# A change to a kernel

A Trainium2 kernel in raw Bass. Each change is traced through the code before it is run; then its result is given, and at the end why.

## The inputs

The reference program's inputs, by name, type and shape:

~~~text
x: float32 [64, 64, 128]
ctx_512: float32 [64, 64, 64]
itok_BxS2xS_0_7: int32 [64, 64, 64]
L0_attn_W_in: float32 [128, 256]
L0_attn_conv_x_w: float32 [128, 1, 4]
L0_attn_conv_x_b: float32 [128]
L0_attn_conv_z_w: float32 [128, 1, 4]
L0_attn_conv_z_b: float32 [128]
L0_attn_W_q: float32 [128, 96]
L0_attn_W_k: float32 [128, 96]
L0_attn_W_v: float32 [128, 192]
L0_attn_W_g: float32 [128, 192]
L0_attn_W_gk: float32 [128, 4]
L0_attn_W_b: float32 [128, 4]
L0_attn_b_b: float32 [4]
L0_attn_A_log: float32 [4]
L0_attn_dt_bias: float32 [4]
L0_attn_g_norm_w: float32 [48]
L0_attn_W_so: float32 [192, 128]
L0_attn_W_out: float32 [256, 128]
L0_xattn_ln1_g: float32 [128]
L0_xattn_ln1_b: float32 [128]
L0_xattn_ln2_g: float32 [128]
L0_xattn_ln2_b: float32 [128]
L0_xattn_a1_wq: float32 [16, 128, 32]
L0_xattn_a1_wk: float32 [16, 128, 32]
L0_xattn_a1_wv: float32 [16, 128, 32]
L0_xattn_a1_li1_w: float32 [512, 128]
L0_xattn_a1_li1_b: float32 [128]
L0_xattn_a1_lnx_g: float32 [128]
L0_xattn_a1_lnx_b: float32 [128]
L0_xattn_a1_lny_g: float32 [128]
L0_xattn_a1_lny_b: float32 [128]
L0_xattn_a1_ln3_g: float32 [128]
L0_xattn_a1_ln3_b: float32 [128]
L0_xattn_a1_li2_w: float32 [128, 512]
L0_xattn_a1_li2_b: float32 [512]
L0_xattn_a1_li3_w: float32 [512, 128]
L0_xattn_a1_li3_b: float32 [128]
L0_xattn_a2_wq: float32 [16, 128, 32]
L0_xattn_a2_wk: float32 [16, 64, 32]
L0_xattn_a2_wv: float32 [16, 64, 32]
L0_xattn_a2_li1_w: float32 [512, 128]
L0_xattn_a2_li1_b: float32 [128]
L0_xattn_a2_lnx_g: float32 [128]
L0_xattn_a2_lnx_b: float32 [128]
L0_xattn_a2_lny_g: float32 [64]
L0_xattn_a2_lny_b: float32 [64]
L0_xattn_a2_ln3_g: float32 [128]
L0_xattn_a2_ln3_b: float32 [128]
L0_xattn_a2_li2_w: float32 [128, 512]
L0_xattn_a2_li2_b: float32 [512]
L0_xattn_a2_li3_w: float32 [512, 128]
L0_xattn_a2_li3_b: float32 [128]
L0_ffn_in_proj_w: float32 [384, 128]
L0_ffn_in_proj_b: float32 [384]
L0_ffn_out_w: float32 [128, 128]
L0_ffn_out_b: float32 [128]
L0_ffn_gate_w: float32 [8, 128]
L0_ffn_gate_b: float32 [8]
L0_ffn_w1: float32 [8, 512, 128]
L0_ffn_b1: float32 [8, 512]
L0_ffn_w2: float32 [8, 128, 512]
L0_ffn_b2: float32 [8, 128]
L0_ffn_ln1_g: float32 [128]
L0_ffn_ln1_b: float32 [128]
L0_ffn_ln2_g: float32 [128]
L0_ffn_ln2_b: float32 [128]
L1_attn_w_qkv: float32 [128, 384]
L1_attn_w_out: float32 [128, 128]
L1_attn_b_out: float32 [128]
L1_xattn_proj_in: float32 [8, 256, 128]
L1_xattn_proj_out: float32 [8, 128, 256]
L1_ffn_Wg: float32 [128, 8]
L1_ffn_W1: float32 [8, 128, 512]
L1_ffn_b1: float32 [8, 512]
L1_ffn_W2: float32 [8, 512, 128]
L1_ffn_b2: float32 [8, 128]
~~~

## The kernel

This version passes the check below. Parts that the changes do not touch are left out, as marked.

~~~python
from contextlib import ExitStack
import numpy as np
import concourse.bass as bass
from concourse import mybir
F32 = mybir.dt.float32
I32 = mybir.dt.int32
ALU = mybir.AluOpType
ACT = mybir.ActivationFunctionType
AX = mybir.AxisListType.X
EPS = 1e-5
NEG = -1e30
NT = 2
W = 128 * NT
NB = 2 * NT
NG = 32 // NT
NS = 4
NP = 8 // NS
def delay(a, b):
    return 60 if a == b else 260 if b == "pe" else 200 if a == "pe" else 140
TL = 1
class Op:
    def __init__(self, eng, fn, waits, sem, ns):
        self.eng, self.fn, self.waits, self.sem, self.ns = eng, fn, waits, sem, ns
        self.used = False
        self.n = None
        self.t = None
class Queues:
    ENG = ("pe", "act", "dve", "pool", "sp")
    def __init__(self):
        self.q = {e: [] for e in self.ENG}
        self.part = {}
        self.slot = -1
    def put(self, eng, fn, *waits, sem=None, ns=150, table=None):
        flat = []
        def add(w):
            if w is None:
                return
            if isinstance(w, Op):
                w.used = True
                flat.append(w)
            else:
                for x in w:
                    add(x)
        add(waits)
        op = Op(eng, fn, flat, sem, ns)
        op.table = table
        self.part.setdefault((eng, self.slot), []).append(op)
        return op
    def merge(self):
# ... lines 50 to 54 left out
        while left:
            best = None
            for k, ops in self.part.items():
                if at[k] == len(ops):
                    continue
                if k not in ready:
                    t = 0.0
                    for w in ops[at[k]].waits:
                        if w.t is None:
                            t = None
                            break
                        t = max(t, w.t + delay(w.eng, k[0]))
                    if t is None:
                        continue
                    ready[k] = t
                start = max(clock[k[0]], ready[k])
                if best is None or (start, ready[k]) < best[0]:
                    best = ((start, ready[k]), k)
            (start, _), k = best
# ... lines 74 to 76 left out
            left -= 1
            if op.table is not None and op.table != table:
                table = op.table
                start += 1283
# ... lines 81 to 83 left out
    def number(self):
        for e in self.ENG:
            n = 0
            for op in self.q[e]:
                if op.sem is None and op.used:
                    n += 1
                    op.n = n
    def emit(self, eng, handle, sems):
        seen = {}
        for op in self.q[eng]:
            need = {}
            for w in op.waits:
                key = w.eng if w.sem is None else w.sem
                val = w.n if w.sem is None else 16
                if need.get(key, 0) < val:
                    need[key] = val
            for key, val in need.items():
                if seen.get(key, 0) < val:
                    seen[key] = val
                    handle.wait_ge(sems[key], val)
            ins = op.fn(handle)
            if op.sem is not None:
                ins.then_inc(sems[op.sem], 16)
            elif op.used:
                ins.then_inc(sems[eng], 1)
def columns(parts):
    at, out = 0, {}
    for name, n in parts:
        out[name] = (at, n)
        at += n
    return out, at
CST, CST_N = columns([
    ("ident", 128), ("le", 128), ("sl", 128), ("nm0", 128), ("nm1", 128), ("nm2", 128), ("nm3", 128), ("nn", 128),
    ("laterT", 64), ("causal", 64), ("m32", 4), ("m8", 16), ("m24", 4), ("tri", 64), ("half", 1), ("one", 1), ("eids", 8),
])
COL, COL_N = columns([
    ("cxw", 4), ("cxb", 1), ("czw", 4), ("czb", 1),
    ("a1_xg", 1), ("a1_xb", 1), ("a1_yg", 1), ("a1_yb", 1), ("a1_3g", 1), ("a1_3b", 1), ("a1_li2b", 4),
    ("a2_xg", 1), ("a2_xb", 1), ("a2_yg", 1), ("a2_yb", 1), ("a2_3g", 1), ("a2_3b", 1), ("a2_li2b", 4),
    ("ipb", 2), ("f_b1", 32), ("g_b1", 32), ("f_b2", 128), ("g_b2", 128),
])
ROW, ROW_N = columns([
    ("ln1g", 128), ("ln1b", 128), ("a1_li1b", 128), ("a1_li3b", 128), ("ln2g", 128), ("ln2b", 128),
    ("a2_li1b", 128), ("a2_li3b", 128), ("vb", 128), ("outb", 128), ("f1g", 128), ("f1b", 128), ("f2g", 128), ("f2b", 128),
    ("bout", 128), ("gnw", 48), ("dtb", 8), ("alog", 4), ("gateb", 8),
])
WA, WA_N = columns([
    ("win", 256), ("wtm", 584), ("wso", 256), ("wout", 256),
    ("a1_wq", 512), ("a1_wk", 512), ("a1_wv", 512), ("a1_li1", 512), ("a1_li2", 512), ("a1_li3", 512),
    ("a2_wq", 512), ("a2_wk", 512), ("a2_wv", 512), ("a2_li1", 512), ("a2_li2", 512), ("a2_li3", 512),
])
WS, WS_N = columns([("ip", 384), ("fo", 128), ("fg", 8), ("qkv", 384), ("lo", 128), ("wg", 8)])
WM_N = 8192
WX_N = 4096
def build(nc, x, ctx, itok, cst, col, row, wa, ws, wf, wx, wl, out):
    Q = Queues()
    put = Q.put
    es = ExitStack()
    with es:
        def sb(name, cols, dt=F32):
            return es.enter_context(nc.sbuf_tensor(name, [128, cols], dt))
        X = sb("X", 32 * 128)
# ... lines 146 to 151 left out
        EA = sb("EA", 4)
        AR_N = 35200
        AR = sb("AR", AR_N)
        PS = es.enter_context(nc.psum_tensor("PS", [128, 8, 512], F32))
        names = list(Queues.ENG)
        dma_names = []
        def c(name, a=0, b=None):
            o, n = CST[name]
            return Cs[:, o + a:o + (n if b is None else b)]
        def cl(name, j=0):
            o, n = COL[name]
            return Cl[:, o + j:o + j + 1]
        def rw(name):
            o, n = ROW[name]
            return Rw[:, o:o + n]
        def w_a(name):
            o, n = WA[name]
            return R0[:, o:o + n]
        def w_s(name):
            o, n = WS[name]
            return Wsm[:, o:o + n]
        ID = c("ident")
        def dma(dst, src, *waits):
            name = f"d{len(dma_names)}"
            dma_names.append(name)
            return put("sp", lambda e: e.dma_start(dst, src), *waits, sem=name)
        def cost(eng, o):
            n = 1
            for d in o.shape[1:]:
                n *= d
            return {"act": 100 + 0.8 * n, "dve": 70 + 1.04 * n, "pool": 60 + 2.2 * n, "pools": 100 + 4.0 * n, "pow": 180 * n}[eng]
        def mm(o, l, r, start, stop, *w):
            return put("pe", lambda e: e.matmul(o, l, r, start=start, stop=stop), *w, ns=1.75 * max(int(np.prod(r.shape[1:])), 64))
        def tr(o, i, *w):
            n = i.shape[0]
            return put("pe", lambda e: e.transpose(o, i, ID[0:n, 0:n]), *w, ns=107)
        def act(o, i, f, *w, bias=0.0, scale=1.0):
            return put("act", lambda e: e.activation(o, i, f, bias=bias, scale=scale), *w, ns=cost("act", o) + (60 if not isinstance(scale, float) else 0),
                       table=f if f in (ACT.Exp, ACT.Silu, ACT.Gelu, ACT.Ln) else None)
        def tt(eng, o, a, b, op, *w):
            return put(eng, lambda e: e.tensor_tensor(o, a, b, op), *w, ns=cost("pow" if op == ALU.pow else eng, o))
        def ts(eng, o, a, s1, s2, op0, op1, *w):
            if op1 is None:
                return put(eng, lambda e: e.tensor_scalar(o, a, s1, None, op0), *w, ns=cost("pools" if eng == "pool" else eng, o))
            return put(eng, lambda e: e.tensor_scalar(o, a, s1, s2, op0, op1), *w, ns=cost("pools" if eng == "pool" else eng, o))
        def stt(o, a, s, b, op0, op1, *w):
            return put("dve", lambda e: e.scalar_tensor_tensor(out=o, in0=a, scalar=s, in1=b, op0=op0, op1=op1), *w, ns=cost("dve", o))
        def red(o, a, op, *w):
            return put("dve", lambda e: e.tensor_reduce(o, a, AX, op), *w, ns=cost("dve", a))
        def cp(eng, o, a, *w):
            if eng == "act":
                return act(o, a, ACT.Copy, *w)
            return put(eng, lambda e: e.tensor_copy(o, a), *w, ns=cost(eng, o))
        def bc(ap, dim, n):
            return ap.unsqueeze(dim).broadcast_to(list(ap.shape[:dim]) + [n] + list(ap.shape[dim:]))
        class Slot:
            def __init__(self, i):
                self.i = i
                self.turn = 0
                self.free = [[] for _ in range(NP)]
                self.end = []
                self.base, self.size = 0, 0
                self.at = 0
            def one(self):
                b = self.turn % NP
                self.turn += 1
                return b, PS[:, NP * self.i + b, :], self.free[b]
            def two(self):
                if self.turn % 2:
                    self.turn += 1
                b = self.turn % NP
                self.turn += 2
                p = NP * self.i + b
                return b, PS[:, p:p + 2, :].rearrange("p a n -> p (a n)"), self.free[b] + self.free[b + 1]
            def read(self, b, tok, n=1):
                for j in range(n):
                    self.free[b + j] = [tok] if isinstance(tok, Op) else list(tok)
            def reset(self):
                self.at = self.base
            def buf(self, n):
                a = self.at
                self.at += n
                assert self.at <= self.base + self.size, (self.at - self.base, self.size)
                return AR[:, a:a + n]
# ... lines 236 to 247 left out
        def stats(src, n, st, mv, rs, *w):
            last = []
            for t in range(n):
                a = put("dve", lambda e, t=t: e.bn_stats(st[:, t, :], src[:, t, :]), *w)
                last.append(a)
            ag = [put("dve", lambda e, t=t: e.bn_aggr(mv[:, t, :], st[:, t, :]), last[t]) for t in range(n)]
            a = ts("dve", rs, mv[:, :, 1], EPS, None, ALU.add, None, ag)
            half = c("half").broadcast_to([128, n])
            b = tt("pool", rs, rs, half, ALU.pow, a, t_cst)
            return ag[-1], b
        def norm(dst, src, n, mv, rs, *w, eng="dve"):
            return [ts(eng, dst[:, t, :], src[:, t, :], mv[:, t, 0:1], rs[:, t:t + 1], ALU.subtract, ALU.mult, *w)
                    for t in range(n)]
        def v3(ap, a):
            return ap.rearrange("p (a b) -> p a b", a=a)
        def flip(s, src, waits, outs):
# ... lines 264 to 266 left out
            for t in range(NT):
                last = tr(ps[0:n, 128 * t:128 * t + 128], src[:, t, :], fr, waits[t] if len(waits) == NT else waits, t_cst)
            done = []
            for eng, o, sc, bi, w in outs:
                if sc is None:
                    done.append(cp(eng, o, ps[0:n, :], last, w))
                elif eng == "act":
                    done.append(act(o, ps[0:n, :], ACT.Identity, last, w, t_col, done[-1:], bias=bi, scale=sc))
                else:
                    done.append(ts(eng, o, ps[0:n, :], sc, bi, ALU.mult, ALU.add, last, w, t_col, done[-1:]))
            s.read(b, done)
            return done
        class Small:
            def __init__(self, s):
                self.st = v3(s.buf(6 * NT), NT)
                self.mv = v3(s.buf(2 * NT), NT)
                self.rs = s.buf(NT)
        def quads(s, D, project, tail, qm, kF, V, v_done, B, oT, scale, mode):
            NA = 2 * NB
            qv = qm.rearrange("p (b j s) -> p b j s", b=NB, j=4)
            P, mx, sm, PT = B["P"], B["mx"], B["sm"], B["PT"]
            P3 = P.rearrange("p (a t) -> p a t", t=64)
            def scores(tok):
                b, S, fr = s.one()
                for i in range(NB):
                    for j in range(4):
                        p, h = j // 2, 64 * (j % 2)
                        last = mm(S[h:h + 64, p * W + i * 64:p * W + i * 64 + 64], qv[:, i, j, :],
                                  kF[:, 64 * i:64 * i + 64], True, True, fr, tok)
                B["qm_free"] = [last]
                return b, S, last
            nxt = scores(project(0))
            yield
            done = []
            for g in range(4):
                b, S, last = nxt
                S3 = S.rearrange("p (a t) -> p a t", t=64)
                if mode == "causal":
                    a = tt("dve", P3, S3, bc(c("causal"), 1, NA), ALU.add, last, B["P_free"])
                    s.read(b, a)
                    m = red(mx, P3, ALU.max, a, B["mx_free"])
                    a = tt("dve", P3, P3, bc(mx, 2, 64), ALU.subtract, m)
                else:
                    m = red(mx, S3, ALU.max, last, B["mx_free"])
                    a = tt("dve", P3, S3, bc(mx, 2, 64), ALU.subtract, m, B["P_free"])
                    s.read(b, a)
                B["mx_free"] = [a]
                e = act(P, P, ACT.Exp, a, scale=scale)
                yield
                if g < 3:
                    tok = project(g + 1)
                r = red(sm, P3, ALU.add, e, B["sm_free"])
                r = put("dve", lambda e_: e_.reciprocal(sm, sm), r, ns=119)
                yield
                b, T, fr = s.one()
                for i in range(NB):
                    last = tr(T[:, 128 * i:128 * i + 128], P[:, 128 * i:128 * i + 128], fr, e)
                B["P_free"] = [last, r]
                if mode == "later":
                    t0 = tt("dve", v3(PT, NA), v3(T, NA), bc(c("laterT"), 1, NA), ALU.mult, last, B["PT_free"])
                else:
                    t0 = cp("act", PT, T, last, B["PT_free"])
                s.read(b, t0)
                yield
                b, O, fr = s.one()
                for p in range(2):
                    for i in range(NT):
                        col0 = (i * 2 + p) * 4 * D
                        last = mm(O[:, col0:col0 + 4 * D], PT[:, p * W + i * 128:p * W + i * 128 + 128],
                                  V[:, i, :, (4 * g + 2 * p) * D:(4 * g + 2 * p + 2) * D], True, True, fr, t0, v_done)
                B["PT_free"] = [last]
                if g < 3:
                    nxt = scores(tok)
                h0 = 0 if D == 32 else 4 * g
                part = []
                for be in range(2):
                    for pi in range(2):
                        i0 = O[64 * pi:64 * pi + 64, 0:8 * NT * D].rearrange(
                            "p (i a e h d) -> p i a e h d", i=NT, a=2, e=2, h=2)[:, :, :, be, pi, :]
                        o0 = oT[64 * be:64 * be + 64, :, :].rearrange(
                            "p i (h d) -> p i h d", d=D)[:, :, h0 + pi:h0 + pi + 3:2, :]
                        r0 = sm[64 * pi:64 * pi + 64, :].rearrange("p (a i e) -> p i a e", a=2, i=NT)[:, :, :, be]
                        part.append(tt("dve", o0, i0, bc(r0, 3, D), ALU.mult, last, r, B["oT_free"]))
                s.read(b, part)
                B["sm_free"] = part
                B["o_done"] = part
                done += part
                if tail is not None:
                    tail(g)
                yield
            B["o_done"] = done
        def zero_half(V, *w):
            return [put("dve", lambda h, e=e: h.memset(V[64 * e:64 * e + 64, :, 1 - e, :], 0.0), *w, ns=500) for e in range(2)]
        def attn_bufs(s):
            return {"P": s.buf(2 * W), "mx": s.buf(2 * NB), "sm": s.buf(2 * NB), "PT": s.buf(2 * W),
                    "P_free": [], "mx_free": [], "sm_free": [], "PT_free": [], "qm_free": [], "oT_free": []}
        def mha(s, pf, xin, xin_done, xb, B, U, mode, ystuff):
            sm = U["small"]
            zx, zy = U["zx"], U["zy"]
            ag, rs = stats(xin, NT, sm.st, sm.mv, sm.rs, xin_done)
            yield
            nz = norm(U["z"], xin, NT, sm.mv, sm.rs, ag, rs)
            t_xb = tt("pool", xb, xin, bc(rw(pf + "_li1b"), 1, NT), ALU.add, xin_done, t_row, U["xb_free"])
            yield
            outs = [("act", zx, cl(pf + "_xg"), cl(pf + "_xb"), U["z_free"])]
            if ystuff is None:
                outs.append(("dve", zy, cl(pf + "_yg"), cl(pf + "_yb"), U["z_free"]))
            d = flip(s, U["z"], nz, outs)
            t_zx = d[0]
            if ystuff is None:
                t_zy = d[1]
                KY = 128
            else:
                yT, t_y = ystuff
                t_zy = flip(s, yT, t_y, [("act", zy[0:64, :], cl(pf + "_yg")[0:64], cl(pf + "_yb")[0:64], U["z_free"])])[0]
                KY = 64
            yield
            V = U["V"]
            v_done = []
            for t in range(NT):
                b, ps, fr = s.one()
                m = mm(ps, zy[0:KY, 128 * t:128 * t + 128], w_a(pf + "_wv")[0:KY, :], True, True, fr, t_zy, t_wa1)
                eng = "act" if t % 2 else "dve"
                part = [cp(eng, V[64 * e:64 * e + 64, t, e, :], ps[64 * e:64 * e + 64, :], m) for e in range(2)]
                v_done += part
                s.read(b, part)
            yield
            oF_done = []
            oT = U["oT"]
            def project(g):
                b, ps, fr = s.one()
                ps = ps[:, 0:W]
                m = mm(ps, w_a(pf + "_wq")[:, 128 * g:128 * g + 128], zx, True, True, fr, t_zx, t_wa1)
                qv = U["qm"].rearrange("p (b j s) -> p b j s", b=NB, j=4)
                q_done = []
                for j in range(4):
                    i0 = ps.rearrange("p (b s) -> p b s", b=NB)
                    if g % 2:
                        q_done.append(act(qv[:, :, j, :], i0, ACT.Copy, m, B["qm_free"], scale=c("m32", j, j + 1)))
                    else:
                        q_done.append(ts("dve", qv[:, :, j, :], i0, c("m32", j, j + 1), None, ALU.mult, None, m, B["qm_free"]))
                s.read(b, q_done)
                b, ps, fr = s.one()
                ps = ps[:, 0:W]
                m = mm(ps, w_a(pf + "_wk")[0:KY, 128 * g:128 * g + 128], zy[0:KY, :], True, True, fr, t_zy)
                k_done = cp("act", U["kF"], ps, m, B["qm_free"])
                s.read(b, k_done)
                return q_done, k_done
            def tail(g):
                b, ps, fr = s.one()
                for t in range(NT):
                    m = tr(ps[:, 128 * t:128 * t + 128], oT[:, t, :], fr, B["o_done"])
                B["oT_free"] = [m]
                oF_done.append(cp("act", U["oF"][:, W * g:W * g + W], ps[:, 0:W], m))
                s.read(b, oF_done[-1])
            yield from quads(s, 32, project, tail, U["qm"], U["kF"], V, [v_done, U["vz"]], B, oT, 32 ** -0.5, mode)
            b, ps, fr = s.one()
            for t in range(NT):
                for g in range(4):
                    m = mm(ps[:, 128 * t:128 * t + 128], U["oF"][:, W * g + 128 * t:W * g + 128 * t + 128],
                           w_a(pf + "_li1")[:, 128 * g:128 * g + 128], g == 0, g == 3, fr, oF_done)
            yield
# ... lines 429 to 438 left out
            yield
            h = U["oF"]
            h_done = []
            for f in range(4):
# ... lines 443 to 455 left out
        def delta(s, G):
# ... lines 457 to 460 left out
            xF = s.buf(W)
            pad = [v3(s.buf(NB * 68), NB) for _ in range(2)]
            cv = [s.buf(W) for _ in range(2)]
            qk = v3(s.buf(NT * 288), NT)
# ... lines 465 to 470 left out
            AT = [s.buf(512) for _ in range(TL)]
            MT = [s.buf(512) for _ in range(TL)]
            XX = [s.buf(512) for _ in range(TL)]
            XT = [s.buf(512) for _ in range(TL)]
            PP = [s.buf(512) for _ in range(TL)]
            ET = [s.buf(512) for _ in range(TL)]
            UU = [s.buf(192) for _ in range(TL)]
            RR = [s.buf(192) for _ in range(TL)]
            o = v3(s.buf(NT * 192), NT)
            sq = o
            sq_o = v3(km[:, 0:192 * NT], NT)
            oF = kq
            yF = cv[0]
            xi = Xv[:, NT * G:NT * G + NT, :]
# ... lines 485 to 495 left out
            for i in range(2):
                b, ps, fr = s.one()
                ps = ps[:, 0:W]
                m = mm(ps, w_a("win")[:, 128 * i:128 * i + 128], xF, True, True, fr, t_xF, t_wa0)
                ev = cp("act", pad[i][:, :, 1:65], ps.rearrange("p (b s) -> p b s", b=NB), m)
                s.read(b, ev)
                wn, bn = ("cxw", "cxb") if i == 0 else ("czw", "czb")
                o3 = v3(cv[i], NB)
                a = ts("dve", o3, pad[i][:, :, 0:64], cl(wn, 0), cl(bn), ALU.mult, ALU.add, ev, z0, t_col)
                for j in range(1, 4):
# ... lines 506 to 574 left out
            for half in range(NT // TL):
                tl = list(range(TL * half, TL * half + TL))
                T = {}
                for i, t in enumerate(tl):
                    GR = v3(PP[i], 4)
# ... lines 580 to 609 left out
                for lv in range(1, 4):
# ... lines 611 to 621 left out
                    for i, t in enumerate(tl):
# ... lines 623 to 630 left out
                        if lv < 3:
# ... lines 632 to 634 left out
                            for h in range(4):
                                m = tr(ps[:, 128 * h:128 * h + 128], XX[i][:, 128 * h:128 * h + 128], fr, T["x", i])
                            T["xt", i] = cp("act", XT[i], ps, m)
                            s.read(b, T["xt", i])
                        else:
# ... lines 640 to 645 left out
                for it in range(4):
                    for i, t in enumerate(tl):
                        src = bv[:, t, :] if it == 0 else RR[i]
                        b, ps, fr = s.one()
                        for h in range(4):
                            m = mm(ps[:, 48 * h:48 * h + 48], XT[i][:, 128 * h:128 * h + 128], src[:, 48 * h:48 * h + 48],
                                   True, True, fr, T["r", i], T["xt", i])
                        T["u", i] = cp("act", UU[i], ps[:, 0:192], m, ufree if it == 0 else T["um", i])
                        s.read(b, T["u", i])
                        T["rm", i] = m
# ... lines 656 to 667 left out
                for i, t in enumerate(tl):
                    b, ps, fr = s.one()
                    for h in range(4):
                        m = mm(ps[:, 48 * h:48 * h + 48], MT[i][:, 128 * h:128 * h + 128], UU[i][:, 48 * h:48 * h + 48],
                               True, True, fr, T["u", i], T["mm", i])
                    o_done.append(cp("act", o[:, t, :], ps[:, 0:192], m))
                    s.read(b, o_done[-1])
                ufree = list(o_done)
                yield
            a = tt("pool", sq_o, o, o, ALU.mult, o_done, t_kb)
            a = red(v3(rn[:, 0:4 * NT], NT), sq_o.rearrange("p t (h d) -> p t h d", d=48), ALU.add, a, t_kb)
            a = ts("dve", rn[:, 0:4 * NT], rn[:, 0:4 * NT], 1.0 / 48, EPS, ALU.mult, ALU.add, a)
            a = tt("pool", rn[:, 0:4 * NT], rn[:, 0:4 * NT], c("half").broadcast_to([128, 4 * NT]), ALU.pow, a)
            yield
            o16 = o.rearrange("p t (h d) -> p (t h) d", d=48)
# ... lines 683 to 687 left out
            for t in range(NT):
                m = tr(ps[:, 128 * t:128 * t + 128], o[:, t, 0:128], fr, a)
            f0 = cp("act", oF[:, 0:W], ps[:, 0:W], m)
            s.read(b, f0)
            b, ps, fr = s.one()
            for t in range(NT):
                m = tr(ps[0:64, 128 * t:128 * t + 128], o[:, t, 128:192], fr, a)
            f1 = cp("act", oF[0:64, W:2 * W], ps[0:64, 0:W], m)
            s.read(b, f1)
            yield
            b, ps, fr = s.one()
            ps = ps[:, 0:W]
            mm(ps, w_a("wso")[:, 0:128], oF[:, 0:W], True, False, fr, f0)
            m = mm(ps, w_a("wso")[0:64, 128:256], oF[0:64, W:2 * W], False, True, f1)
            y = cp("act", yF, ps, m, e_vg, e_qk)
            s.read(b, y)
            yield
# ... lines 705 to 707 left out
                m = mm(ps[:, 128 * t:128 * t + 128], cv[1][:, 128 * t:128 * t + 128], w_a("wout")[:, 128:256], False, True, s_done)
            a = tt("dve", xi, v3(ps[:, 0:W], NT), xi, ALU.add, m)
            s.read(b, a)
            xw[G] = [a]
            s.end = [a]
            yield
        def xattn(s, G):
            s.reset()
            end = s.end
            sm = Small(s)
            sm2 = Small(s)
            x1 = v3(s.buf(W), NT)
            x3 = v3(s.buf(W), NT)
            eT = v3(s.buf(64 * NT), NT)
            U = {"small": sm, "z": v3(s.buf(W), NT), "zx": s.buf(W), "zy": s.buf(W), "V": s.buf(1024 * NT).rearrange("p (t e n) -> p t e n", t=NT, e=2),
                 "qm": s.buf(4 * W), "kF": s.buf(W), "oT": v3(s.buf(W), NT), "oF": s.buf(4 * W),
                 "xo": v3(s.buf(W), NT), "z_free": [], "xb_free": [], "xo_free": []}
            xb = v3(s.buf(W), NT)
            B = attn_bufs(s)
            vz = zero_half(U["V"], end)
            xi = Xv[:, NT * G:NT * G + NT, :]
            t_e = dma(eT, ctx[W * G:W * (G + 1), :].rearrange("(t p) d -> p t d", p=128), end)
            ag, rs = stats(xi, NT, sm.st, sm.mv, sm.rs, xw[G], end)
            r2 = s.buf(NT)
            a = tt("pool", r2, sm.rs, sm.rs, ALU.mult, rs, end)
            a = tt("pool", r2, r2, sm.mv[:, :, 1], ALU.mult, a)
            a = ts("pool", r2, r2, EPS, None, ALU.add, None, a)
            a = tt("pool", r2, r2, c("half").broadcast_to([128, NT]), ALU.pow, a)
            a = tt("pool", sm.rs, sm.rs, r2, ALU.mult, a)
            yield
            nz = norm(x1, xi, NT, sm.mv, sm.rs, ag, a)
# ... lines 739 to 742 left out
            yield
            U["vz"] = vz
            yield from mha(s, "a1", x1, a, xb, B, U, "later", None)
            b, ps, m, t_r = U["res"]
# ... lines 747 to 762 left out
        def small_attn(s, src, src_done, wqkv, qb, kb, vb, mode, waits, N):
            qF, kF, V, qm, oT, B = N["qF"], N["kF"], N["V"], N["qm"], N["oT"], N["B"]
            b, ps, fr = s.one()
            ps = ps[:, 0:W]
            m = mm(ps, wqkv[:, 0:128], src, True, True, fr, src_done, waits)
            if qb is None:
                tq = cp("act", qF, ps, m)
            else:
                tq = act(qF, ps, ACT.Identity, m, bias=qb)
            s.read(b, tq)
            b, ps, fr = s.one()
            ps = ps[:, 0:W]
            m = mm(ps, wqkv[:, 128:256], src, True, True, fr, src_done)
            if kb is None:
                tk = cp("dve", kF, ps, m)
            else:
                tk = ts("dve", kF, ps, kb, None, ALU.add, None, m)
            s.read(b, tk)
            yield
            b, ps, fr = s.one()
            for t in range(NT):
                m = mm(ps[:, 128 * t:128 * t + 128], src[:, 128 * t:128 * t + 128], wqkv[:, 256:384], True, True, fr)
            tv = []
            for e in range(2):
                r = slice(64 * e, 64 * e + 64)
                if vb is None:
                    tv.append(cp("act", V[r, :, e, :], v3(ps[r, 0:W], NT), m))
                else:
                    tv.append(tt("dve", V[r, :, e, :], v3(ps[r, 0:W], NT), bc(vb[r], 1, NT), ALU.add, m))
            s.read(b, tv)
            tv = tv + N["vz"]
            yield
            def project(g):
                qv = qm.rearrange("p (b j s) -> p b j s", b=NB, j=4)
                qd = []
                for j in range(4):
                    i0 = qF.rearrange("p (b s) -> p b s", b=NB)
                    mk = c("m8", 4 * g + j, 4 * g + j + 1)
                    if j < 3:
                        qd.append(act(qv[:, :, j, :], i0, ACT.Copy, tq, B["qm_free"], scale=mk))
                    else:
                        qd.append(ts("dve", qv[:, :, j, :], i0, mk, None, ALU.mult, None, tq, B["qm_free"]))
                return qd, tk
            yield from quads(s, 8, project, None, qm, kF, V, tv, B, oT, N["scale"], mode)
            done = B["o_done"]
            b, ps, fr = s.one()
            for t in range(NT):
                m = tr(ps[:, 128 * t:128 * t + 128], oT[:, t, :], fr, done)
            N["o"] = (b, ps, m)
            yield
        def small_bufs(s, scale):
            V = s.buf(2 * W).rearrange("p (t e n) -> p t e n", t=NT, e=2)
            return {"qF": s.buf(W), "kF": s.buf(W), "V": V, "vz": zero_half(V, s.end), "qm": s.buf(4 * W), "oT": v3(s.buf(W), NT),
                    "B": attn_bufs(s), "scale": scale}
        def gates(s, lg, gt, waits, cmp, aux, n):
            c4 = cmp.rearrange("p (t e f) -> p t e f", t=n, e=8)
            tri = c("tri").rearrange("p (e f) -> p e f", e=8)
            rk = v3(aux[:, 0:8 * n], n)
            mx, sm = aux[:, 8 * n:9 * n], aux[:, 9 * n:10 * n]
            last = []
            for t in range(n):
                lf = bc(lg[:, t, :], 1, 8)
                le_ = bc(lg[:, t, :], 2, 8)
                a = tt("dve", c4[:, t], lf, le_, ALU.is_equal, waits)
                a = tt("dve", c4[:, t], c4[:, t], tri, ALU.mult, a)
                b = tt("dve", cmp2(s)[:, t], lf, le_, ALU.is_gt, waits)
                last.append(tt("dve", c4[:, t], c4[:, t], cmp2(s)[:, t], ALU.add, a, b))
            a = red(rk, c4, ALU.add, last)
            a = ts("dve", rk, rk, 1.5, None, ALU.is_lt, None, a)
            m = red(mx, lg, ALU.max, waits)
            b = tt("dve", gt, lg, bc(mx, 2, 8), ALU.subtract, m)
            e = act(gt, gt, ACT.Exp, b)
            e = tt("dve", gt, gt, rk, ALU.mult, e, a)
            r = red(sm, gt, ALU.add, e)
            r = put("dve", lambda h: h.reciprocal(sm, sm), r)
            return tt("dve", gt, gt, bc(sm, 2, 8), ALU.mult, r)
        def cmp2(s):
            return s.cmp2
        def experts(s, tF, t_done, gt, g_done, WE, t_w, b1, b2, acc, acc_done, hb, gT, nf, end):
            nh = len(hb)
            w1 = WE[0].rearrange("p (e f) -> p e f", e=8)
            w2 = WE[1].rearrange("p (e f d) -> p e f d", e=8, f=nf)
            if b2 is not None:
                b, ps, fr = s.one()
                for t in range(NT):
                    m = tr(ps[0:8, 128 * t:128 * t + 128], gt[:, t, :], fr, g_done)
                a = cp("act", gT[0:8, :], ps[0:8, 0:W], m, end)
                s.read(b, a)
                b, ps, fr = s.one()
# ... lines 852 to 859 left out
            def second(e, hd):
                h = hb[e % nh]
                b, ps, fr = s.one()
                for t in range(NT):
                    for f in range(nf):
                        m = mm(ps[:, 128 * t:128 * t + 128], h[:, W * f + 128 * t:W * f + 128 * t + 128],
                               w2[:, e, f, :], f == 0, f == nf - 1, fr, hd)
                hfree[e % nh] = [m]
                for t in range(NT):
                    acc_t[t] = stt(acc[:, t, :], ps[:, 128 * t:128 * t + 128], gt[:, t, e:e + 1], acc[:, t, :],
                                   ALU.mult, ALU.add, m, g_done, acc_t[t])
                s.read(b, list(acc_t))
            for e in range(8):
                hd = []
                for f in range(nf):
# ... lines 875 to 877 left out
                    o = hb[e % nh][:, W * f:W * f + W]
                    bi = b1[:, nf * e + f:nf * e + f + 1] if b1 is not None else 0.0
                    if f % 4 == 3:
                        a = ts("dve", o, ps, bi, 0.0, ALU.add, ALU.max, m, hfree[e % nh])
                    else:
                        a = act(o, ps, ACT.Relu, m, hfree[e % nh], bias=bi)
                    s.read(b, a)
                    hd.append(a)
                    if f % 2:
                        yield
                if pend is not None:
                    second(*pend)
                    yield
# ... lines 891 to 895 left out
        def sweep(gen, size, base):
            for i, s in enumerate(slots):
                s.base, s.size = base + i * size, size
                Q.slot = i
                mine = list(range(i, NG, NS))
                if i % 2 and len(gen) > 1:
                    order = [(gen[0], mine[0])]
                    for a, b in zip(mine, mine[1:]):
# ... lines 904 to 911 left out
        def join():
            both = [t for s in slots for t in s.end]
            for s in slots:
                s.end = list(both)
            return both
        sweep([delta, xattn], AR_N // NS, 0)
        ph1 = join()
        WM = AR[:, 0:8192]
        WX = AR[:, 8192:12288]
        CF = AR[:, 12288:16384]
        SF = WX
# ... lines 923 to 948 left out
        def across(s, G):
            s.reset()
            N = small_bufs(s, 8 ** -0.5)
# ... lines 952 to 964 left out
        def moe_bufs(s):
            s.cmp2 = s.buf(64 * NT).rearrange("p (t e f) -> p t e f", t=NT, e=8)
            return {"small": Small(s), "z": v3(s.buf(W), NT), "x": v3(s.buf(W), NT), "xF": s.buf(W),
                    "cmp": s.buf(64 * NT), "aux": s.buf(10 * NT), "lg": v3(s.buf(8 * NT), NT), "gt": v3(s.buf(8 * NT), NT),
                    "h": [s.buf(4 * W) for _ in range(2)], "gT": s.buf(W)}
        def ffn0(s, G):
            s.reset()
            U = moe_bufs(s)
# ... lines 973 to 1013 left out
        def attn1(s, G):
# ... lines 1015 to 1017 left out
            N = small_bufs(s, 128 ** -0.5)
# ... lines 1019 to 1038 left out
        def xattn1(s, G):
            s.reset()
            U = moe_bufs(s)
# ... lines 1042 to 1055 left out
            for e in range(8):
                a = stt(pr, iti, float(e), cx, ALU.is_equal, ALU.mult, t_c, t_i, prf)
                a = red(U["gt"][:, :, e], pr, ALU.add, a)
                prf = [a]
                gd.append(a)
# ... lines 1061 to 1066 left out
        def ffn1(s, G):
            s.reset()
            U = moe_bufs(s)
# ... lines 1070 to 1078 left out
            for t in range(NT):
                m = mm(ps[:, 8 * t:8 * t + 8], U["xF"][:, 128 * t:128 * t + 128], w_s("wg"), True, True, fr, t_F)
            l = cp("dve", U["lg"], v3(ps[:, 0:8 * NT], NT), m)
            s.read(b, l)
            gd = gates(s, U["lg"], U["gt"], [l], U["cmp"], U["aux"], NT)
# ... lines 1084 to 1096 left out
        sems = {n: es.enter_context(nc.semaphore("s_" + n)) for n in names + dma_names}
# ... lines 1098 to 1101 left out
        def _(e):
            Q.emit("pe", e, sems)
        @block.vector
        def _(e):
            Q.emit("dve", e, sems)
        @block.scalar
        def _(e):
            Q.emit("act", e, sems)
        @block.gpsimd
        def _(e):
            Q.emit("pool", e, sems)
        @block.sync
        def _(e):
            Q.emit("sp", e, sems)
            for st in stores:
                e.wait_ge(sems[st.sem], 16)
ctxk_holder = [None]
def constants():
    p = np.arange(128)
    r, q = p[:, None], p[None, :]
    same = (r // 64) == (q // 64)
    parts = {"ident": r == q, "le": same & (r <= q), "sl": same & (q < r)}
    for lv in range(4):
        n = 2 ** lv
        parts[f"nm{lv}"] = -1.0 * (((r // (2 * n)) == (q // (2 * n))) & ((q // n) % 2 == 1) & ((r // n) % 2 == 0))
    parts["nn"] = -1.0 * (same & (r // 16 < q // 16))
    t = np.arange(64)[None, :]
    parts["laterT"] = (r % 64) > t
    parts["causal"] = NEG * (t > (r % 64))
    parts["m32"] = (r // 32) == np.arange(4)[None, :]
    parts["m8"] = (r // 8) == np.arange(16)[None, :]
    parts["m24"] = (r // 24) == np.arange(4)[None, :]
    e = np.arange(8)
    parts["tri"] = np.broadcast_to((e[None, :] < e[:, None]).reshape(1, 64), (128, 64))
    parts["half"] = np.full((128, 1), -0.5)
    parts["one"] = np.full((128, 1), 1.0)
    parts["eids"] = np.broadcast_to(e[None, :], (128, 8))
    return np.concatenate([np.asarray(parts[n], np.float32).reshape(128, -1) for n in CST], axis=1)
def kernel(**inputs):
    import numpy as _np
    import concourse.bacc as _bacc
    from concourse import mybir as _mybir
    from concourse.bass_utils import run_bass_kernel_spmd as _run
    I = {k: _np.asarray(v) for k, v in inputs.items() if hasattr(v, "shape")}
    def rows(a, n=128):
        a = a.reshape(a.shape[0], -1)
        if a.shape[0] == n:
            return a
        return _np.concatenate([a, _np.zeros((n - a.shape[0], a.shape[1]), a.dtype)], axis=0)
    def split(a, n):
        return a.reshape(n, 128, -1).transpose(1, 0, 2).reshape(128, -1)
    A, Xn, Fn = "L0_attn_", "L0_xattn_", "L0_ffn_"
    wa = {"win": I[A + "W_in"],
          "wtm": _np.concatenate([I[A + n] for n in ("W_v", "W_g", "W_gk", "W_b", "W_q", "W_k")], axis=1),
          "wso": _np.concatenate([I[A + "W_so"][:128], rows(I[A + "W_so"][128:])], axis=1),
          "wout": split(I[A + "W_out"], 2)}
    col = {"cxw": I[A + "conv_x_w"][:, 0, :], "cxb": I[A + "conv_x_b"][:, None],
           "czw": I[A + "conv_z_w"][:, 0, :], "czb": I[A + "conv_z_b"][:, None]}
    for pf in ("a1", "a2"):
        k = Xn + pf + "_"
        for n in ("wq", "wk", "wv"):
            wa[pf + "_" + n] = rows(I[k + n].transpose(1, 0, 2).reshape(I[k + n].shape[1], 512))
        wa[pf + "_li1"] = split(I[k + "li1_w"], 4)
        wa[pf + "_li2"] = I[k + "li2_w"]
        wa[pf + "_li3"] = split(I[k + "li3_w"], 4)
        for n, m in (("xg", "lnx_g"), ("xb", "lnx_b"), ("yg", "lny_g"), ("yb", "lny_b"), ("3g", "ln3_g"), ("3b", "ln3_b")):
            col[pf + "_" + n] = rows(I[k + m][:, None])
        col[pf + "_li2b"] = I[k + "li2_b"].reshape(4, 128).T
    col["ipb"] = I[Fn + "in_proj_b"][:256].reshape(2, 128).T
    col["f_b1"] = I[Fn + "b1"].reshape(32, 128).T
    col["g_b1"] = I["L1_ffn_b1"].reshape(32, 128).T
    col["f_b2"] = rows(I[Fn + "b2"])
    col["g_b2"] = rows(I["L1_ffn_b2"])
    row = {"ln1g": Xn + "ln1_g", "ln1b": Xn + "ln1_b", "a1_li1b": Xn + "a1_li1_b", "a1_li3b": Xn + "a1_li3_b",
           "ln2g": Xn + "ln2_g", "ln2b": Xn + "ln2_b", "a2_li1b": Xn + "a2_li1_b", "a2_li3b": Xn + "a2_li3_b",
# ... lines 1177 to 1188 left out
    v2 = I["L1_ffn_W2"].reshape(8, 4, 128, 128).transpose(2, 0, 1, 3).reshape(128, -1)
    def pack(parts, order):
        return _np.ascontiguousarray(_np.concatenate([parts[n] for n in order], axis=1))
    arrays = {
        "x": I["x"].reshape(4096, 128),
# ... lines 1194 to 1205 left out
    for name, a in arrays.items():
        a = _np.ascontiguousarray(a)
        feeds[f"in_{name}"] = a
        ap[name] = nc.dram_tensor(f"in_{name}", a.shape, _mybir.dt.from_np(a.dtype), kind="ExternalInput").ap()
    out = nc.dram_tensor("out_0", (4096, 128), _mybir.dt.float32, kind="ExternalOutput").ap()
# ... lines 1211 to 1216 left out
~~~

## The check

Each version is built for the chip and then run in the instruction-level simulator with its race detector on. The run must end, and the outputs must be finite and agree with the reference within bounds. A version can fail by a data race, a semaphore race, a deadlock, NaN or inf, wrong values, a read of memory that it has not written, or a refusal by the build. The simulator fills memory that was never written with NaN and refuses most reads of bytes that still belong to an earlier tile.

## Change 1, to the kernel above

~~~diff
--- before.py
+++ after.py
@@ -114,7 +114,7 @@
     return out, at
 CST, CST_N = columns([
     ("ident", 128), ("le", 128), ("sl", 128), ("nm0", 128), ("nm1", 128), ("nm2", 128), ("nm3", 128), ("nn", 128),
-    ("laterT", 64), ("causal", 64), ("m32", 4), ("m8", 16), ("m24", 4), ("tri", 64), ("half", 1), ("one", 1), ("eids", 8),
+    ("laterT", 64), ("causal", 64), ("m8", 4), ("m24", 4), ("tri", 64), ("half", 1), ("one", 1), ("eids", 8),
 ])
 COL, COL_N = columns([
     ("cxw", 4), ("cxb", 1), ("czw", 4), ("czb", 1),
@@ -283,34 +283,38 @@
                 self.rs = s.buf(NT)
         def quads(s, D, project, tail, qm, kF, V, v_done, B, oT, scale, mode):
             NA = 2 * NB
-            qv = qm.rearrange("p (b j s) -> p b j s", b=NB, j=4)
             P, mx, sm, PT = B["P"], B["mx"], B["sm"], B["PT"]
             P3 = P.rearrange("p (a t) -> p a t", t=64)
+            P4 = P.rearrange("p (z a t) -> p z a t", z=2, t=64)
+            mx4 = v3(mx, 2)
             def scores(tok):
-                b, S, fr = s.one()
+                b, S, fr = s.two()
+                last = [None] * 4
                 for i in range(NB):
                     for j in range(4):
-                        p, h = j // 2, 64 * (j % 2)
-                        last = mm(S[h:h + 64, p * W + i * 64:p * W + i * 64 + 64], qv[:, i, j, :],
-                                  kF[:, 64 * i:64 * i + 64], True, True, fr, tok)
-                B["qm_free"] = [last]
+                        p, h, rows = j // 2, 64 * (j % 2), slice(32 * j, 32 * j + 32)
+                        last[j] = mm(S[h:h + 64, 512 * p + i * 64:512 * p + i * 64 + 64], qm[rows, 64 * i:64 * i + 64],
+                                  kF[rows, 64 * i:64 * i + 64], True, True, fr, tok)
+                B["qm_free"] = last
                 return b, S, last
             nxt = scores(project(0))
             yield
             done = []
             for g in range(4):
                 b, S, last = nxt
-                S3 = S.rearrange("p (a t) -> p a t", t=64)
+                S4 = v3(S, 2)[:, :, 0:W].rearrange("p z (a t) -> p z a t", t=64)
                 if mode == "causal":
-                    a = tt("dve", P3, S3, bc(c("causal"), 1, NA), ALU.add, last, B["P_free"])
-                    s.read(b, a)
+                    a = tt("dve", P4, S4, bc(bc(c("causal"), 1, NB), 1, 2), ALU.add, last, B["P_free"])
+                    s.read(b, a, 2)
                     m = red(mx, P3, ALU.max, a, B["mx_free"])
                     a = tt("dve", P3, P3, bc(mx, 2, 64), ALU.subtract, m)
                 else:
-                    m = red(mx, S3, ALU.max, last, B["mx_free"])
-                    a = tt("dve", P3, S3, bc(mx, 2, 64), ALU.subtract, m, B["P_free"])
-                    s.read(b, a)
+                    m = red(mx4, S4, ALU.max, last, B["mx_free"])
+                    a = tt("dve", P4, S4, bc(mx4, 3, 64), ALU.subtract, m, B["P_free"])
+                    s.read(b, a, 2)
                 B["mx_free"] = [a]
+                if tail is not None and g > 0:
+                    tail(g - 1)
                 e = act(P, P, ACT.Exp, a, scale=scale)
                 yield
                 if g < 3:
@@ -332,28 +336,32 @@
                 for p in range(2):
                     for i in range(NT):
                         col0 = (i * 2 + p) * 4 * D
-                        last = mm(O[:, col0:col0 + 4 * D], PT[:, p * W + i * 128:p * W + i * 128 + 128],
-                                  V[:, i, :, (4 * g + 2 * p) * D:(4 * g + 2 * p + 2) * D], True, True, fr, t0, v_done)
+                        if D == 32:
+                            Vi = V[:, i, :, (4 * g + 2 * p) * D:(4 * g + 2 * p + 2) * D]
+                        else:
+                            Vi = V[:, i, :, :].rearrange("p e (j g d) -> p e j g d", j=4, g=4)[:, :, 2 * p:2 * p + 2, g, :]
+                        last = mm(O[:, col0:col0 + 4 * D], PT[:, p * W + i * 128:p * W + i * 128 + 128], Vi, True, True, fr, t0, v_done)
                 B["PT_free"] = [last]
-                if g < 3:
-                    nxt = scores(tok)
-                h0 = 0 if D == 32 else 4 * g
                 part = []
                 for be in range(2):
                     for pi in range(2):
                         i0 = O[64 * pi:64 * pi + 64, 0:8 * NT * D].rearrange(
                             "p (i a e h d) -> p i a e h d", i=NT, a=2, e=2, h=2)[:, :, :, be, pi, :]
                         o0 = oT[64 * be:64 * be + 64, :, :].rearrange(
-                            "p i (h d) -> p i h d", d=D)[:, :, h0 + pi:h0 + pi + 3:2, :]
+                            "p i (h d) -> p i h d", d=D)[:, :, pi:pi + 3:2, :] if D == 32 else \
+                            oT[64 * be:64 * be + 64, :, :].rearrange(
+                            "p i (h d) -> p i h d", d=D)[:, :, g + 4 * pi:g + 4 * pi + 9:8, :]
                         r0 = sm[64 * pi:64 * pi + 64, :].rearrange("p (a i e) -> p i a e", a=2, i=NT)[:, :, :, be]
                         part.append(tt("dve", o0, i0, bc(r0, 3, D), ALU.mult, last, r, B["oT_free"]))
                 s.read(b, part)
                 B["sm_free"] = part
                 B["o_done"] = part
                 done += part
-                if tail is not None:
-                    tail(g)
+                if g < 3:
+                    nxt = scores(tok)
                 yield
+            if tail is not None:
+                tail(3)
             B["o_done"] = done
         def zero_half(V, *w):
             return [put("dve", lambda h, e=e: h.memset(V[64 * e:64 * e + 64, :, 1 - e, :], 0.0), *w, ns=500) for e in range(2)]
@@ -397,14 +405,7 @@
                 b, ps, fr = s.one()
                 ps = ps[:, 0:W]
                 m = mm(ps, w_a(pf + "_wq")[:, 128 * g:128 * g + 128], zx, True, True, fr, t_zx, t_wa1)
-                qv = U["qm"].rearrange("p (b j s) -> p b j s", b=NB, j=4)
-                q_done = []
-                for j in range(4):
-                    i0 = ps.rearrange("p (b s) -> p b s", b=NB)
-                    if g % 2:
-                        q_done.append(act(qv[:, :, j, :], i0, ACT.Copy, m, B["qm_free"], scale=c("m32", j, j + 1)))
-                    else:
-                        q_done.append(ts("dve", qv[:, :, j, :], i0, c("m32", j, j + 1), None, ALU.mult, None, m, B["qm_free"]))
+                q_done = [cp("dve" if g % 2 == 0 else "act", U["qm"], ps, m, B["qm_free"])]
                 s.read(b, q_done)
                 b, ps, fr = s.one()
                 ps = ps[:, 0:W]
@@ -720,7 +721,7 @@
             x3 = v3(s.buf(W), NT)
             eT = v3(s.buf(64 * NT), NT)
             U = {"small": sm, "z": v3(s.buf(W), NT), "zx": s.buf(W), "zy": s.buf(W), "V": s.buf(1024 * NT).rearrange("p (t e n) -> p t e n", t=NT, e=2),
-                 "qm": s.buf(4 * W), "kF": s.buf(W), "oT": v3(s.buf(W), NT), "oF": s.buf(4 * W),
+                 "qm": s.buf(W), "kF": s.buf(W), "oT": v3(s.buf(W), NT), "oF": s.buf(4 * W),
                  "xo": v3(s.buf(W), NT), "z_free": [], "xb_free": [], "xo_free": []}
             xb = v3(s.buf(W), NT)
             B = attn_bufs(s)
@@ -793,15 +794,11 @@
             tv = tv + N["vz"]
             yield
             def project(g):
-                qv = qm.rearrange("p (b j s) -> p b j s", b=NB, j=4)
-                qd = []
-                for j in range(4):
-                    i0 = qF.rearrange("p (b s) -> p b s", b=NB)
-                    mk = c("m8", 4 * g + j, 4 * g + j + 1)
-                    if j < 3:
-                        qd.append(act(qv[:, :, j, :], i0, ACT.Copy, tq, B["qm_free"], scale=mk))
-                    else:
-                        qd.append(ts("dve", qv[:, :, j, :], i0, mk, None, ALU.mult, None, tq, B["qm_free"]))
+                mk = c("m8", g, g + 1)
+                if g % 2:
+                    qd = act(qm, qF, ACT.Copy, tq, B["qm_free"], scale=mk)
+                else:
+                    qd = ts("pool", qm, qF, mk, None, ALU.mult, None, tq, B["qm_free"])
                 return qd, tk
             yield from quads(s, 8, project, None, qm, kF, V, tv, B, oT, N["scale"], mode)
             done = B["o_done"]
@@ -812,7 +809,7 @@
             yield
         def small_bufs(s, scale):
             V = s.buf(2 * W).rearrange("p (t e n) -> p t e n", t=NT, e=2)
-            return {"qF": s.buf(W), "kF": s.buf(W), "V": V, "vz": zero_half(V, s.end), "qm": s.buf(4 * W), "oT": v3(s.buf(W), NT),
+            return {"qF": s.buf(W), "kF": s.buf(W), "V": V, "vz": zero_half(V, s.end), "qm": s.buf(W), "oT": v3(s.buf(W), NT),
                     "B": attn_bufs(s), "scale": scale}
         def gates(s, lg, gt, waits, cmp, aux, n):
             c4 = cmp.rearrange("p (t e f) -> p t e f", t=n, e=8)
@@ -1128,8 +1125,7 @@
     t = np.arange(64)[None, :]
     parts["laterT"] = (r % 64) > t
     parts["causal"] = NEG * (t > (r % 64))
-    parts["m32"] = (r // 32) == np.arange(4)[None, :]
-    parts["m8"] = (r // 8) == np.arange(16)[None, :]
+    parts["m8"] = (r // 8) % 4 == np.arange(4)[None, :]
     parts["m24"] = (r // 24) == np.arange(4)[None, :]
     e = np.arange(8)
     parts["tri"] = np.broadcast_to((e[None, :] < e[:, None]).reshape(1, 64), (128, 64))
~~~

### Trace

1. Hunks in diff order.
 - `CST`: `m32` goes and `m8` shrinks from 16 to 4 columns.
 - `quads`/`scores`: `s.two()` replaces `s.one()`; K=32 row slices of `qm` and `kF`; outputs in two banks; `last` becomes a list of four.
 - Softmax reads: the `S4`, `P4` and `mx4` views, `s.read(b, a, 2)`, and `tail(g - 1)` moved after the score read.
 - PV matmul: `Vi` is strided for D=8. The `oT` head slices change, `scores(tok)` moves after `part`, and `tail(3)` follows the loop.
 - `mha.project`: one copy into `qm` replaces four masked ones.
 - `xattn`, `small_bufs`: `qm` goes from 4*W to W columns.
 - `small_attn.project`: one masked multiply, on act for odd g and pool for even g.
 - `constants`: `m8 = (r // 8) % 4 == column`.

2. Constants. `CST_N` and the concatenation both come from the same `CST` table. `m8` is [128,4], as declared. `c("m8", g, g + 1)` for g=0..3 stays inside it. The printed uses of `m32` are all removed.

3. PSUM slots. With NS=4, NP=2, slot i owns banks 2i and 2i+1. Does `two()` take a bank that is still in use? In mha at g=0, scores takes both banks and `s.read(b, a, 2)` records the reader on each. `project(1)` then takes banks 0 and 1, T takes 0, O takes 1, and each is followed by its own `s.read`. `scores(tok)` comes after `s.read(b, part)`, so `self.free[b] + self.free[b + 1]` holds `t0` and `part`.
 At g=1, `tail(0)` takes 0, project takes 1 and 0, T takes 1, O takes 0. The turn is odd, so `two()` skips to even and waits on `part` (bank 0) and `t0` (bank 1). g=2 is the same. At g=3 no new scores are issued, and `tail(3)` takes a bank after the last read is recorded. In small attention only T and O alternate. No bank is allocated between a scores call and its read record, since `tail(g - 1)` sits after that record. The move of scores below `part` is what makes this hold.

4. Do two row tiles meet in one bank and quadrant? j=0 uses rows 0-31 and writes bank p=0, partitions 0-63; j=1 uses rows 32-63 and writes bank 0, partitions 64-127. j=2 and j=3 do the same in bank p=1. Over i=0..3 each bank half sees one row tile only. The Trainium skill's PSUM page quotes a vendor rule per bank, while its measured collision between row tiles is per bank and quadrant. Under the measured rule this is clean; under the vendor's wording j=0 and j=1 share a bank. This remains a small risk. Earlier full-array writes into those banks are separated by their readers' waits. Every group is one matmul with start True, so cleared bits lose nothing.

5. Operand legality. `qm[rows, 64i:64i+64]` and `kF[rows, ...]` both start at partition 0, 32, 64 or 96. The output starts at 0 or 64 with M=64. The skill's TensorE page lists 0/32/64/96 as valid starts, so j=3 is allowed. Output columns reach 512+192+64=768; each 64-column write stays inside one bank.

6. Semaphores. `last[j]` at i=3 gives four ops, all passed as waits and so all `used`. `emit` takes the largest number, last[3].n, a count that needs all four increments. Other slots' PE ops may be merged between them, but the skill's TensorE page says MATMULs complete in program order, row tiles included. `B["qm_free"] = last` covers all four readers before `project(g + 1)` overwrites `qm` and `kF`.

7. Views. S has 1024 columns; `v3(S,2)[:, :, 0:W]` takes 256 from each bank, and `S4` is [128,2,4,64]. `P4` maps z to p*256, which matches old P. `mx4` is [128,2,4]; `bc(mx4,3,64)` and the doubly broadcast causal mask give [128,2,4,64]. All have three free dims, as the kept `part` operands do. DVE has one PSUM input in each. Columns W..511 of each bank are never read, so unwritten bytes there do not matter.

8. Heads, D=32. Row block j of `qm` is head 4g+j, formerly selected by `m32`; a K=32 slice gives the same sum. Copying all 128 rows from `ps` writes every byte that scores reads.

9. Heads, D=8. The mask keeps rows with (r//8)%4 == g, so slice j holds head 4j+g and the other rows multiply as zero. `Vi` reshapes 128 as (j g d) and takes j=2p,2p+1 at g: [128,2,2,8], 32 elements in order e, j, d, matching `col0 + 4 * D` and the (e h d) reading of O. For output, h=pi and a=p mean head 4(2a+pi)+g. The slice `g + 4 * pi : g + 4 * pi + 9 : 8` gives g=0,pi=0: 0 and 8; g=1,pi=1: 5 and 13; g=3,pi=1: 7 and 15, with end 16. Over g and pi all 16 heads are written once, so the later transpose reads no unwritten column.

10. Delayed tail. Does `tail(g - 1)` read the wrong `o_done` or overwritten `oT`? At g=1, `B["o_done"]` is still the parts of g=0. The tail sets `oT_free` before the g=1 parts are put, and those wait for it. `tail(3)` runs before `B["o_done"] = done`. The li1 matmuls wait for `oF_done`, which by then has four entries. Closed.

11. Softmax buffers. P is rewritten after `P_free` (transposes and `r`), `mx` after the previous subtract, `sm` after the previous parts. In causal mode the bank release is tied to the add, the only PSUM reader. The recurrences are unchanged.

12. Pool multiply. Its operands `qF`, `qm` and the mask are SBUF, so no PSUM reaches pool. It waits for `tq` and `qm_free`; alternating act and pool writers of `qm` are separated by the four score matmuls. The constant load was already waited on by pool in `stats` through `t_cst`. At a group's start, `tq` follows the projection matmul and its source, whose left-out callers carry `s.end`.

13. Space shrinks by 3*W columns per user. Any scratch use of `qm` in left-out lines of across, attn1 or xattn cannot be judged. All waits point at ops put earlier, so the moves form no cycle.

14. Forecast: the riskiest new access is the row-tiled score write. It is closed by `512 * p` with `h = 64 * (j % 2)`, one row tile per bank half, and by the wait on all four of `last`. Remaining doubt lies in same-bank row tiles and the partition-96 start. No fault was found in the printed lines, so a pass is expected.

Verdict before the run: it passes the check (chance of passing: 77 in 100).

### Result

The version passed the check.

## Why change 1 passed

A near version failed with a data race:

~~~text
PsumBankConflict: PSUM bank conflict (core 0): DVE READ(PS) and the earlier PE WRITE(PS) both use PSUM bank 0, partitions 0-31, and nothing orders them: the earlier instruction is PE instruction #780 and engine DVE is only synchronized with PE instructions through #778.
Prior Instruction I-1071 :  PE Matmult out=[dt.float32@PS_set+128:[[4096, 128], [1, 128]]] in=[dt.float32@Cs_set:[[1234, 128], [1, 128]], dt.float32@AR_set+4132:[[35200, 128], [1, 128]]] start_tensor_calc=True stop_tensor_calc=True is_transpose=True tile_size=(128, 128) tile_position=(0, 0)  update:S[s_pe]++1
[cut]
~~~

From that version to this one:

~~~diff
--- before.py
+++ after.py
@@ -290,10 +290,11 @@
             def scores(tok):
                 b, S, fr = s.two()
+                last = [None] * 4
                 for i in range(NB):
                     for j in range(4):
                         p, h, rows = j // 2, 64 * (j % 2), slice(32 * j, 32 * j + 32)
-                        last = mm(S[h:h + 64, 512 * p + i * 64:512 * p + i * 64 + 64], qm[rows, 64 * i:64 * i + 64],
+                        last[j] = mm(S[h:h + 64, 512 * p + i * 64:512 * p + i * 64 + 64], qm[rows, 64 * i:64 * i + 64],
                                   kF[rows, 64 * i:64 * i + 64], True, True, fr, tok)
-                B["qm_free"] = [last]
+                B["qm_free"] = last
                 return b, S, last
             nxt = scores(project(0))
@@ -313,4 +314,6 @@
                     s.read(b, a, 2)
                 B["mx_free"] = [a]
+                if tail is not None and g > 0:
+                    tail(g - 1)
                 e = act(P, P, ACT.Exp, a, scale=scale)
                 yield
@@ -357,7 +360,7 @@
                 if g < 3:
                     nxt = scores(tok)
-                if tail is not None:
-                    tail(g)
                 yield
+            if tail is not None:
+                tail(3)
             B["o_done"] = done
         def zero_half(V, *w):
~~~

The change could most easily have broken at the PSUM banks. Each slot has `NP` = 2, and `two()` takes both, so from `scores(tok)` until `s.read(b, a, 2)` the slot has no spare bank. The free lists still name the earlier readers, so another `one()` would be handed a bank of live scores.

The near version did this: `tail(g)` directly followed `scores(tok)`. The message fits. After `two()` the turn is even, so the tail gets bank 0. The transpose writes `PS` at +128, and its input is at `AR` 4132. By the `buf` sizes `oT` starts at 4004, so 4132 is `oT[:, 1, :]`, the tail's second transpose. That is PE #780. DVE is synchronized only through #778, likely the last score matmul, so nothing orders #780 against the DVE read, likely the score read. The transposes would also overwrite score columns 0-255.

In this version `tail(g - 1)` stands after `s.read(b, a, 2)`, so its transposes wait for the DVE reader, and `tail(3)` runs when no scores are outstanding.

The original kernel was protected because `scores` took one bank by `one()` and the tail took the other. The deciding rule, that a bank may be handed out again only after its reader is recorded, comes from the code; the ordering demand comes from the message.

The trace in hindsight. The forecast was right, and step 3 decided it: "No bank is allocated between a scores call and its read record, since `tail(g - 1)` sits after that record."

Step 3 then ends falsely: "The move of scores below `part` is what makes this hold." The near version also had `scores(tok)` below `part` and failed. That move only makes the free list name O's readers; the delayed tail keeps the banks unallocated.

The run settles for the checker, not the chip, the doubts of steps 4 and 14: two row tiles in different quadrants of one bank, and operands starting at partition 96. Step 4's gap between the vendor's per-bank wording and the per-quadrant measurement stays open on hardware. Steps 12 and 13 touch left-out callers; step 6 relies on `merge`, also partly left out.

To carry over. When a PSUM allocation grows to take every bank of a rotating set, list each later allocation made before its reader is recorded; any such allocation gets a live bank with a stale free list.
